# A change to a kernel

A Trainium2 kernel in raw Bass. Each change is traced through the code before it is run; then its result is given, and at the end why.

## The inputs

From the reference program:

~~~python
kernel_name = 'mk_flamingo_gated_d1_seqx_r4_b375f2'
~~~

The reference program's inputs, by name, type and shape:

~~~text
x: float32 [4, 512, 512]
ctx_1024: float32 [4, 512, 256]
g_xattn: float32 [1]
g_ffn: float32 [1]
L0_xattn_in_proj_w: float32 [512, 256]
L0_xattn_conv_w: float32 [512, 4]
L0_xattn_conv_b: float32 [512]
L0_xattn_x_proj_w: float32 [48, 512]
L0_xattn_dt_proj_w: float32 [512, 16]
L0_xattn_dt_proj_b: float32 [512]
L0_xattn_A_log: float32 [512, 16]
L0_xattn_D: float32 [512]
L0_ffn_W1: float32 [7, 512, 512]
L0_ffn_Wg: float32 [7, 512, 512]
L0_ffn_W2: float32 [7, 512, 512]
L0_ffn_Ws1: float32 [512, 512]
L0_ffn_Wsg: float32 [512, 512]
L0_ffn_Ws2: float32 [512, 512]
L0_ffn_gate_w: float32 [512, 7]
L0_ffn_gate_b: float32 [7]
L0_ffn_biases: float32 [7]
~~~

## The kernel

This version passes the check below. Parts that the changes do not touch are left out, as marked.

~~~python
from contextlib import ExitStack
import concourse.bass as bass
from concourse import mybir
F32 = mybir.dt.float32
F32R = mybir.dt.float32r
ALU = mybir.AluOpType
ACT = mybir.ActivationFunctionType
AX_X = mybir.AxisListType.X
P = 128
NAMES = ["x", "ctxT", "g_xattn", "g_ffn", "in_wT", "conv_w", "conv_b", "xproj_wT", "dt_wT", "dt_b", "A_log", "D",
         "W1", "Wg", "W2", "Ws1", "Wsg", "Ws2", "gate_w", "gate_b", "biases", "ident", "earlier"]
def gated_block(nc, t, out):
    NB, L, DI = t["x"].shape
    DM = t["ctxT"].shape[1]
    NE = t["W1"].shape[0]
    DS = t["A_log"].shape[1]
    DC = t["conv_w"].shape[1]
    DR = t["dt_wT"].shape[0]
    XP = DR + 2 * DS
    TOP_K = 3
    EPS = 1e-5
    T = DI // P
    KM = DM // P
    STEPS = NE + 1
# ... lines 25 to 28 left out
    split_dram = nc.dram_tensor("split_scratch", (STEPS, 3, P, T, 2 * DI), F32, kind="Internal").ap()
    with ExitStack() as ctx:
        def sb(name, shape, dt=F32):
            return ctx.enter_context(nc.sbuf_tensor(name, shape, dt))
        def sem(name):
            return ctx.enter_context(nc.semaphore(name))
        in_w = sb("in_w", [P, KM, DI])
        xproj_w = sb("xproj_w", [P, T, XP])
        dt_w = sb("dt_w", [DR, DI])
        conv_w = sb("conv_w", [P, T, DC])
# ... lines 39 to 49 stand in the diff
        gw_raw = sb("gw_raw", [P, T, NE])
        gw_hi = sb("gw_hi", [P, T, P], F32R)
# ... lines 52 to 54 left out
        ident = sb("ident", [P, P])
# ... lines 56 to 58 left out
        delta = sb("delta", [P, T, L])
        y_rows = sb("y_rows", [P, T, DI])
        z2 = sb("z2", [P, T, L])
        x1 = z2
        x_rows = delta
# ... lines 64 to 67 left out
        dA = [sb(f"dA{i}", [P, T, L]) for i in range(2)]
# ... lines 69 to 77 left out
        h_tmp = [sb(f"h_tmp{i}", [P, L]) for i in range(2)]
# ... lines 79 to 83 left out
        lmax = sb("lmax", [P, T])
        probs = sb("probs", [P, T, NE])
# ... lines 86 to 92 stand in the diff
        ps_h1 = [ctx.enter_context(nc.psum_tensor(f"ps_h1{i}", [P, L], F32)) for i in range(2)]
        ps_hg = ctx.enter_context(nc.psum_tensor("ps_hg", [P, L], F32))
        ps_y = [ctx.enter_context(nc.psum_tensor(f"ps_y{i}", [P, L], F32)) for i in range(3)]
        ps_mid = [ctx.enter_context(nc.psum_tensor(f"ps_mid{i}", [P, L], F32)) for i in range(2)] + [ps_y[2]]
        conv_ps = [ps_h1[0], ps_h1[1], ps_hg, ps_y[0]]
        first_y = conv_ps
# ... lines 99 to 101 left out
        setup_v = sem("setup_v")
        setup_a = sem("setup_a")
# ... lines 104 to 117 left out
        raw_ld1 = sem("raw_ld1")
        raw_ld2 = sem("raw_ld2")
# ... lines 120 to 126 stand in the diff
        ln_ready = sem("ln_ready")
        carry1 = sem("carry1")
# ... lines 129 to 131 left out
        du_ready = sem("du_ready")
        zstat = sem("zstat")
        zvar = sem("zvar")
        mv_done = sem("mv_done")
        zrstd = sem("zrstd")
        zn_ready = sem("zn_ready")
        zt_ready = sem("zt_ready")
        zero_done = sem("zero_done")
        da_ready = sem("da_ready")
        bmul_done = sem("bmul_done")
        scan_done = sem("scan_done")
        y_ready = sem("y_ready")
# ... lines 144 to 151 left out
        r_exp = sem("r_exp")
        coef_ready = sem("coef_ready")
# ... lines 154 to 160 stand in the diff
        y_done = sem("y_done")
        acc_done = sem("acc_done")
# ... lines 163 to 176 left out
        mid_read = [sem(f"mid_read{i}") for i in range(3)]
# ... lines 178 to 183 left out
        def some(count):
            return not (isinstance(count, int) and count <= 0)
# ... lines 186 to 193 left out
        def conv_in(m, et):
            return dA[0][:, et, :] if some(m) else conv_ps[et][:]
        def bcast(a, n):
            return a.rearrange("(a n) -> a n", a=1).broadcast_to([P, n])
        FRONT = ["xproj", "init0", "dt0", "init1", "dt1", "ccols", "dt2", "init2", "dt3", "init3", "z0", "z1", "z2", "z3"]
        FIRST_FRONT = ["xproj", "dt0", "dt1", "dt2", "dt3", "ccols", "z0", "z1", "z2", "z3"]
# ... lines 200 to 204 left out
        def mid(m, place):
            if not some(m):
                bank = FIRST_BANKS[place]
                return bank, FIRST_BANKS[:place].count(bank)
            return place % 2, 1 + place // 2 + MID_FIRST[place % 2] + MID_TURN // 2 * (m - 1)
        def taken(m, place):
            bank, before = mid(m, place)
            return mid_read[bank], before + 1
# ... lines 213 to 216 left out
        def front_place(m, name):
            return front_names(m).index(name)
# ... lines 219 to 223 left out
        def _(sp):
# ... lines 225 to 238 left out
            def load_xin(m):
                sp.wait_ge(scan_done, 2 * (DS * m - 1))
                sp.dma_start(dA[0][:], xin_dram[bass.ds(m, 1)].rearrange("a p t l -> p (a t) l")).then_inc(xin_ld, 16)
            def load_x(m):
                if some(m):
                    sp.wait_ge(scan_done, 2 * DS * m)
                sp.dma_start(dA[1][:], t["x"][bass.ds(m, 1)].rearrange("a (i p) d -> p (a i) d", p=P)).then_inc(xz_ld, 16)
# ... lines 246 to 248 left out
            def store_xd(m):
                sp.wait_ge(*taken(m, front_place(m, "xproj")))
# ... lines 251 to 282 left out
            def fetch_part(w, b, e, j):
# ... lines 284 to 290 left out
                sp.wait_ge(split_st[w][j], 16 * STEPS)
# ... lines 292 to 385 left out
            for i in range(T):
                sp.wait_ge(acc_done, T * (STEPS * NB - 1) + i + 1)
# ... lines 388 to 390 left out
        def _(pe):
# ... lines 392 to 417 left out
            def mid_free(bank, before):
                if some(before):
                    pe.wait_ge(mid_read[bank], before)
            def front(m, *names):
                for name in names:
# ... lines 423 to 425 left out
                    if kind == "xproj":
                        for et in range(T):
                            pe.wait_ge(u_ready, T * m + et + 1)
                            mm = pe.matmul(ps[0:XP, :], xproj_w[:, et, :], u[:, et, :], start=et == 0, stop=et == T - 1)
                    elif kind == "init":
                        for et in range(T):
                            mm = pe.matmul(ps[:, et * P:(et + 1) * P], u[:, et, i * P:(i + 1) * P], diag_D[:, et, :],
                                           start=True, stop=True)
                    elif kind == "dt":
                        pe.wait_ge(*taken(m, front_place(m, "xproj")))
                        mm = pe.matmul(ps[:], dt_w[:, i * P:(i + 1) * P], xdbl[0:DR, :], start=True, stop=True)
                    elif kind == "ccols":
                        pe.wait_ge(*taken(m, front_place(m, "xproj")))
                        for i in range(T):
                            mm = pe.matmul(ps[:, i * DS:(i + 1) * DS], xdbl[0:XP, i * P:(i + 1) * P],
                                           ident[0:XP, XP - DS:XP], start=True, stop=True)
                    else:
                        pe.wait_ge(zn_ready, T * (m + 1))
                        for et in range(T):
                            mm = pe.transpose(ps[:, et * P:(et + 1) * P], dA[1][:, et, i * P:(i + 1) * P], ident[:])
                    mm.then_inc(mid_done[bank], 1)
            def first_init(i):
                for et in range(T):
                    mm = pe.matmul(first_y[i][:, et * P:(et + 1) * P], u[:, et, i * P:(i + 1) * P], diag_D[:, et, :],
                                   start=et == 0, stop=False)
                mm.then_inc(init_done, 1)
            def first_add(n, i):
                pe.wait_ge(*taken(0, sum_place(0, n, i)))
                pe.matmul(first_y[i][:], ident[:], y_rows[:, i, :], start=False, stop=n == DS - 1).then_inc(first_sum, 1)
            def state_to_rows(m, n, i):
                bank, before = mid(m, sum_place(m, n, i))
                pe.wait_ge(scan_done, 2 * (DS * m + n + 1))
                mid_free(bank, before)
                for et in range(T):
                    mm = pe.transpose(ps_mid[bank][:, et * P:(et + 1) * P], st[n % 2][:, et, i * P:(i + 1) * P], ident[:])
                mm.then_inc(mid_done[bank], 1)
            def x2_to_columns(m):
                for i in range(T):
                    pe.wait_ge(x2_ready, T * m + i + 1)
                    if i < T // 2:
                        bank, before = mid(m, column_place(m, i))
                        ps, done = ps_mid[bank], mid_done[bank]
                        mid_free(bank, before)
# ... lines 469 to 475 stand in the diff
            def router_columns(b):
                bank, before = mid_router(b, 0)
                mid_free(bank, before)
                for k in range(T):
                    mm = three_passes(ps_mid[bank][:], [gw_hi[:, k, :], gw_lo[:, k, :]], [x_hi[:, k, :], x_lo[:, k, :]],
                                      ((0, 0), (0, 1), (1, 0)), k == 0, k == T - 1)
                mm.then_inc(mid_done[bank], 1)
            def router_rows(b):
                bank, before = mid_router(b, 1)
                pe.wait_ge(mid_read[0], mid_router(b, 0)[1] + 1)
                mid_free(bank, before)
                for i in range(T):
                    mm = pe.matmul(ps_mid[bank][:, i * 8:i * 8 + NE], logits_T[:, i * P:(i + 1) * P], ident[0:NE, 0:NE],
                                   start=True, stop=True)
                mm.then_inc(mid_done[bank], 1)
            def weights_ready(w, step, j):
                if isinstance(step, int) and step < STEPS:
# ... lines 493 to 495 left out
                else:
                    pe.wait_ge(split_ld[w][j], 16 * (step - STEPS + 1))
# ... lines 498 to 504 stand in the diff
                if j >= 1:
                    pe.wait_ge(h_made, T * step + j)
# ... lines 507 to 512 left out
            def down_high(step, tiles):
                for j in range(T):
                    pe.wait_ge(hh_ready, T * step + j + 1)
                    weights_ready(2, step, j)
                    for i in tiles:
                        three_passes(ps_y[i % 3][:], [h_hi[:, j, i * P:(i + 1) * P]], [half(2, j, 0), half(2, j, 1)],
                                     ((0, 0), (0, 1)), j == 0, False)
            def down_low(step, tiles):
                for i in tiles:
# ... lines 522 to 526 left out
            def step_(step, between=lambda g: None, before_down=None):
                for j in range(T):
                    up(step, j)
                    between(2 * j)
                    gate(step, j)
                    between(2 * j + 1)
                if some(step):
                    pe.wait_ge(acc_done, T * step)
                down_high(step, (0, 1))
                between(2 * T)
                down_low(step, (0, 1))
                between(2 * T + 1)
                down_high(step, (2,))
                down_low(step, (2,))
                between(2 * T + 2)
# ... lines 542 to 544 left out
                between(2 * T + 3)
            def shared_step(b, m=None):
                def between(g):
                    if g == 1:
                        router_columns(b)
                    if g == 3:
                        router_rows(b)
                    if m is not None:
                        front(m, *{5: ("xproj", "init0"), 6: ("dt0", "init1"), 7: ("dt1", "ccols"), 8: ("dt2", "init2"),
                                   9: ("dt3", "init3"), 10: ("z0", "z1")}.get(g, ()))
                pe.wait_ge(col_read, T // 2 * (b + 1))
                step_(STEPS * b, between)
            def state_sums(m, first):
                def between(g):
                    n = first + g // T
                    if 0 <= n < DS:
                        state_to_rows(m, n, g % T)
                    if first == DS - 1 and g == 2 * T + 2:
                        x2_to_columns(m)
                return between
            def batch(b, m):
                shared_step(b, m)
                step_(STEPS * b + 1, lambda g: front(m, *{4: ("z2",), 5: ("z3",)}.get(g, ())))
                for e in range(2, NE):
                    step_(STEPS * b + e, state_sums(m, 3 * (e - 2)))
                step_(STEPS * b + NE, state_sums(m, DS - 1))
            pe.wait_ge(setup_v, 1)
            keep_warm(WARM_START, ps_h1[0])
            pe.wait_ge(in_w_ld, 16)
            pe.wait_ge(ctx_ld, 16)
            for et in range(T):
                in_proj(0, et)
# ... lines 577 to 583 stand in the diff
            for i in range(T):
                first_init(i)
# ... lines 586 to 588 left out
            front(0, "z1", "z2", "z3")
            for et in range(AHEAD):
                in_proj(2, et)
            for n in range(DS):
# ... lines 593 to 603 left out
                first_add(n, 0)
                state_to_rows(0, n, 3)
# ... lines 606 to 612 stand in the diff
            with pe.Fori(1, NB - 1) as b:
                batch(b, b + 1)
            shared_step(NB - 1)
            with pe.Fori(1, STEPS) as e:
                step_(STEPS * (NB - 1) + e)
        @block.scalar
        def _(act):
            first = [
                (conv_w[:], t["conv_w"].rearrange("(t p) c -> p t c", p=P)),
                (conv_b[:], t["conv_b"]),
            ]
# ... lines 624 to 630 stand in the diff
            def front_conv(m, tiles=range(T)):
                if some(m):
                    act.wait_ge(bmul_done, 2 * DS * m)
                if some(m):
                    act.wait_ge(xin_ld, 16 * m)
                for et in tiles:
                    if not some(m):
# ... lines 638 to 659 stand in the diff
                bank, before = mid(m, front_place(m, f"init{i}"))
                act.wait_ge(mid_done[bank], before + 1)
                act.activation(y_rows[:, i, :], ps_mid[bank][:], ACT.Copy).then_inc(mid_read[bank], 1)
            def front_xd(m):
                bank, before = mid(m, front_place(m, "xproj"))
                act.wait_ge(mid_done[bank], before + 1)
                if some(m):
                    act.wait_ge(xd_st, 16 * m)
                act.activation(xdbl[:], ps_mid[bank][0:XP, :], ACT.Copy).then_inc(mid_read[bank], 1)
            def front_ccols(m):
                bank, before = mid(m, front_place(m, "ccols"))
                act.wait_ge(mid_done[bank], before + 1)
                ps = ps_mid[bank][:, 0:T * DS].rearrange("p (t n) -> p t n", t=T)
                act.activation(c_cols[:], ps, ACT.Copy).then_inc(mid_read[bank], 1)
            def front_dt(m, et):
                if et == 0:
                    act.wait_ge(u_ready, T * (m + 1))
                bank, before = mid(m, front_place(m, f"dt{et}"))
                act.wait_ge(mid_done[bank], before + 1)
                act.activation(dA[0][:, et, :], ps_mid[bank][:], ACT.Abs, bias=dt_b[:, et:et + 1]).then_inc(dt_read, 1)
                act.activation(delta[:, et, :], ps_mid[bank][:], ACT.Relu, bias=dt_b[:, et:et + 1]).then_inc(mid_read[bank], 1)
                act.wait_ge(dt_read, T * m + et + 1)
                act.activation(dA[0][:, et, :], dA[0][:, et, :], ACT.Exp, scale=-1.0).then_inc(e_ready, 1)
            def front_ln(m, tiles):
                if 0 in tiles:
                    if some(m):
                        act.wait_ge(xh_ready, T * m)
                for et in tiles:
                    act.wait_ge(e_ready, T * m + et + 1)
                    act.activation(st[0][:, et, :], dA[0][:, et, :], ACT.Ln, bias=ones[:, 0:1]).then_inc(ln_ready, 1)
            def decay(m, n, et):
# ... lines 691 to 693 left out
                if et % 2 == 0 and some(DS * m + n - 1):
                    act.wait_ge(scan_done, 2 * (DS * m + n - 2) + et // 2 + 1)
                act.activation(dA[odd][:, et, 1:L], delta[:, et, 1:L], ACT.Exp,
                               scale=neg_A[:, et, n:n + 1]).then_inc(da_ready, 1)
            def decays(m, first, last):
                for q in range(first, last):
                    if q < T * DS:
                        decay(m, q // T, q % T)
            def first_scale(n, i):
# ... lines 703 to 706 left out
                act.activation(y_rows[:, i, :], ps_mid[bank][:], ACT.Copy, scale=c_cols[:, i, n:n + 1]).then_inc(mid_read[bank], 1)
            def stage(m, et):
                bank, q = stage_bank(m, et)[0], T * (m - 1) + et
                if q >= 2:
                    act.wait_ge(xin_st[et % 2], 16 * (q // 2))
                act.wait_ge(inproj_done, T * m + et + 1)
                act.activation(staged[et % 2], bank[:], ACT.Copy).then_inc(in_staged, 1)
                act.wait_ge(in_staged, q + 1)
                act.dma_start(xin_dram[m][:, et, :], staged[et % 2]).then_inc(xin_st[et % 2], 16)
            def x_high(m):
                for i in range(T):
                    if i < T // 2:
                        bank, before = mid(m, column_place(m, i))
                        act.wait_ge(mid_done[bank], before + 1)
                        ps = ps_mid[bank]
                    else:
                        act.wait_ge(col_done, T // 2 * m + i - T // 2 + 1)
                        ps = ps_h1[i % 2]
                    ps = ps[:].rearrange("p (k l) -> p k l", k=T)
                    act.activation(x_hi[:, :, i * P:(i + 1) * P], ps, ACT.Copy).then_inc(xh_ready, 1)
            def router_exp(b):
                act.wait_ge(r_sub, b + 1)
                act.activation(probs[:], logits[:], ACT.Exp).then_inc(r_exp, 1)
            def router_columns(b):
# ... lines 731 to 733 left out
                act.activation(logits_T[:], ps_mid[bank][0:NE, :], ACT.Copy).then_inc(mid_read[bank], 1)
            def router_rows(b):
                bank, before = mid_router(b, 1)
                act.wait_ge(mid_done[bank], before + 1)
                if some(b):
                    act.wait_ge(r_exp, b)
                ps = ps_mid[bank][:, 0:8 * T].rearrange("p (i e) -> p i e", e=8)[:, :, 0:NE]
                act.activation(logits[:], ps, ACT.Copy).then_inc(mid_read[bank], 1)
            def split_hi(step, w, name, j):
                act.wait_ge(raw_ld[w], 16 * (step + 1))
                if some(step):
                    act.wait_ge(split_st[w][j], 16 * step)
                sel = (slice(None), slice(None), slice(j * P, (j + 1) * P)) if w < 2 else (slice(None), j)
                act.activation(half(w, j, 0), w_raw[w][sel], ACT.Copy).then_inc(name, 1)
            def up(step, between=None, split=True, after=None):
                for j in range(T):
# ... lines 750 to 756 stand in the diff
                        between(j)
                    act.wait_ge(h_made, T * step + j + 1)
                    act.activation(h_hi[:, j, :], h_tmp[j % 2][:], ACT.Copy).then_inc(hh_ready, 1)
                    if split:
                        split_hi(step + 1, 1, wgh, j)
                    if after:
                        after(j)
            def split_down(step, tiles=range(T)):
                for j in tiles:
# ... lines 766 to 769 left out
            def first_round(step):
                return isinstance(step, int) and step < STEPS
            def shared_step(b, m=None):
                def between(j):
# ... lines 774 to 787 stand in the diff
                    if j == 2:
                        front_xd(m)
                        front_init(m, 0)
                    if j == 3:
                        front_dt(m, 1)
                        front_ccols(m)
                        for et in range(2, T):
# ... lines 795 to 819 stand in the diff
                    x_high(0)
                    front_conv(m)
                shared_step(b, m)
# ... lines 823 to 856 stand in the diff
                front_dt(0, et)
            front_ccols(0)
# ... lines 859 to 868 stand in the diff
                decays(0, T * (n + 2), T * (n + 2) + 2)
                for i in range(T):
                    first_scale(n, i)
                decays(0, T * (n + 2) + 2, T * (n + 3))
# ... lines 873 to 875 left out
                if n % 2 and q < 2 * T:
                    stage(2 + q // T, q % T)
            for b in range(NB - 1):
                batch(b, b + 1)
# ... lines 880 to 885 stand in the diff
        def _(dve):
            def front_conv(m, taps):
                for k in taps:
                    back_ = DC - 1 - k
                    for et in range(T):
# ... lines 891 to 894 left out
                        dve.scalar_tensor_tensor(out=u[:, et, back_:L], in0=conv_in(m, et)[:, 0:L - back_],
                                                 scalar=conv_w[:, et, k:k + 1], in1=u[:, et, back_:L],
                                                 op0=ALU.mult, op1=ALU.add).then_inc(conv_done, 1)
            def first_conv(et):
                for k in range(DC - 1):
# ... lines 900 to 902 left out
                    else:
                        dve.wait_ge(conv_done, (DC - 1) * et + k)
# ... lines 905 to 924 stand in the diff
                for i in range(T):
                    last = dve.bn_aggr(mv[:, i, :], bn[:, i, :])
                last.then_inc(mv_done, 1)
                dve.wait_ge(mv_done, 2 * m + (1 if stat_done is zstat else 2))
                dve.tensor_scalar(var_eps[:], mv[:, :, 1], EPS, None, ALU.add).then_inc(var_done, 1)
            def front_z_stats(m, tiles):
                dve.wait_ge(xz_ld, 16 * (m + 1))
                for i in tiles:
                    dve.bn_stats(bn[:, i, :], dA[1][:, i, :]).then_inc(zstat, 1)
            def front_zn(m):
                dve.wait_ge(zrstd, m + 1)
# ... lines 936 to 947 stand in the diff
                else:
                    dve.wait_ge(delta_ready, T * (m + 1))
                dve.memset(dA[odd][:, :, 0:1], 0.0).then_inc(zero_done, 1)
            def front_carry(m, tiles):
                for et in tiles:
                    dve.wait_ge(e_ready, T * m + et + 1)
                    dve.tensor_scalar(st[1][:, et, :], dA[0][:, et, :], 1.0, None, ALU.add).then_inc(carry1, 1)
                for et in tiles:
                    dve.wait_ge(carry1, T * m + et + 1)
                    dve.scalar_tensor_tensor(out=st[1][:, et, :], in0=st[1][:, et, :], scalar=-1.0, in1=dA[0][:, et, :],
                                             op0=ALU.add, op1=ALU.subtract).then_inc(carry2, 1)
                for et in tiles:
                    dve.wait_ge(carry2, T * m + et + 1)
                    dve.wait_ge(*taken(m, front_place(m, f"dt{et}")))
                    dve.tensor_tensor(delta[:, et, :], delta[:, et, :], st[1][:, et, :], ALU.subtract).then_inc(carry3, 1)
            def front_delta(m):
                for et in range(T):
                    dve.wait_ge(ln_ready, T * m + et + 1)
                    dve.wait_ge(carry3, T * m + et + 1)
                    dve.tensor_tensor(delta[:, et, :], delta[:, et, :], st[0][:, et, :], ALU.add).then_inc(delta_ready, 1)
                front_zero(m, 0)
            def front_du(m):
                dve.wait_ge(delta_ready, T * (m + 1))
                if some(m):
                    dve.wait_ge(*taken(m, front_place(m, "init3")))
# ... lines 973 to 980 stand in the diff
                if h == 0:
                    dve.wait_ge(bc_ld[odd], 16 * (DS // RING * m + n // RING + 1))
                    dve.wait_ge(du_ready, m + 1)
                dve.tensor_tensor(st[odd][:, two], u[:, two],
                                  b_all[odd][:].rearrange("p (a l) -> p a l", a=1).broadcast_to([P, 2, L]),
                                  ALU.mult).then_inc(bmul_done, 1)
            def scan(m, n, h):
# ... lines 988 to 990 left out
                flat = [v[odd][:, 2 * h:2 * h + 2].rearrange("p t l -> p (t l)") for v in (dA, st)]
                dve.tensor_tensor_scan(flat[1], flat[0], flat[1], 0.0, ALU.mult, ALU.add).then_inc(scan_done, 1)
            def sum_rows(m, n, i):
                bank, before = mid(m, sum_place(m, n, i))
                dve.wait_ge(mid_done[bank], before + 1)
                dve.scalar_tensor_tensor(out=y_rows[:, i, :], in0=ps_mid[bank][:], scalar=c_cols[:, i, n:n + 1],
                                         in1=y_rows[:, i, :], op0=ALU.mult, op1=ALU.add).then_inc(mid_read[bank], 1)
            def slot(m, n, r):
# ... lines 999 to 1003 left out
                if n < DS:
# ... lines 1005 to 1018 stand in the diff
                for i in tiles:
                    dve.wait_ge(y_ready, T * m + i + 1)
                    dve.tensor_tensor(x1[:, i, :], y_rows[:, i, :], x_rows[:, i, :], ALU.add).then_inc(x1_ready, 1)
                for i in tiles:
                    dve.wait_ge(x1_ready, T * m + i + 1)
                    dve.bn_stats(bn[:, i, :], x1[:, i, :]).then_inc(x2stat, 1)
            def make_x2(m):
                dve.wait_ge(x2rstd, m + 1)
                for i in range(T):
                    dve.tensor_scalar(st[0][:, i, :], x1[:, i, :], mv[:, i, 0:1], rstd[:, i:i + 1],
                                      ALU.subtract, ALU.mult).then_inc(x2_ready, 1)
            def x_low(m):
                for i in range(T):
                    if i < T // 2:
                        bank, before = mid(m, column_place(m, i))
                        ps, read = ps_mid[bank], mid_read[bank]
                    else:
                        ps, read = ps_h1[i % 2], col_read
# ... lines 1037 to 1040 left out
            def router(m, part):
                links = 12
                first = 6
                done = [first if part else 0]
                def link(ins):
                    done[0] += 1
                    ins.then_inc(r_chain, 1)
                    dve.wait_ge(r_chain, links * m + done[0])
                def over(v):
                    return v.rearrange("p (t a) -> p t a", a=1).broadcast_to([P, T, NE])
                gb = gate_b[:].rearrange("p (a e) -> p a e", a=1).broadcast_to([P, T, NE])
                bb = biases[:].rearrange("p (a e) -> p a e", a=1).broadcast_to([P, T, NE])
                if part == 0:
                    dve.wait_ge(mid_read[1], mid_router(m, 1)[1] + 1)
                    link(dve.tensor_tensor(logits[:], logits[:], gb, ALU.add))
                    link(dve.tensor_reduce(lmax[:], logits[:], AX_X, ALU.max))
                    dve.tensor_tensor(logits[:], logits[:], over(lmax[:]), ALU.subtract).then_inc(r_sub, 1)
                    dve.wait_ge(r_exp, m + 1)
                    link(dve.tensor_reduce(psum_[:], probs[:], AX_X, ALU.add))
                    link(dve.reciprocal(psum_[:], psum_[:]))
                    link(dve.tensor_tensor(probs[:], probs[:], over(psum_[:]), ALU.mult))
                    link(dve.tensor_tensor(biased[:], probs[:], bb, ALU.add))
                    assert done[0] == first
                    return
                mine = biased[:].rearrange("p t (e a) -> p t e a", a=1).broadcast_to([P, T, NE, NE])
                other = biased[:].rearrange("p t (a e) -> p t a e", a=1).broadcast_to([P, T, NE, NE])
                tie = earlier[:].rearrange("p (a e) f -> p a e f", a=1).broadcast_to([P, T, NE, NE])
                for i in range(T):
                    dve.tensor_tensor(eq[:, i], other[:, i], mine[:, i], ALU.is_equal)
                    last = dve.tensor_tensor(gt[:, i], other[:, i], mine[:, i], ALU.is_gt)
                link(last)
                for i in range(T):
                    last = dve.tensor_tensor(eq[:, i], eq[:, i], tie[:, i], ALU.mult)
                link(last)
                link(dve.tensor_tensor(gt, gt, eq, ALU.add))
                link(dve.tensor_reduce(rank[:], gt, AX_X, ALU.add))
                link(dve.scalar_tensor_tensor(out=coef[:], in0=rank[:], scalar=float(TOP_K), in1=probs[:],
                                              op0=ALU.is_lt, op1=ALU.mult))
# ... lines 1079 to 1085 stand in the diff
            def step_(step, e, between=lambda p: None):
# ... lines 1087 to 1104 stand in the diff
                between(2 * T)
                add_out(0)
                between(2 * T + 1)
                add_out(1)
                between(2 * T + 2)
                add_out(2)
                between(2 * T + 3)
                add_out(3)
            dve.memset(ones[:], 1.0)
            dve.memset(gw_hi[:].bitcast(F32), 0.0)
            dve.memset(gw_lo[:].bitcast(F32), 0.0)
            dve.memset(minus_half[:], -0.5).then_inc(setup_v, 1)
# ... lines 1117 to 1142 stand in the diff
            front_delta(0)
# ... lines 1144 to 1152 stand in the diff
                if n >= 2:
                    bank, before = mid(0, sum_place(0, n - 2, T - 1))
# ... lines 1155 to 1165 left out
            def batch(b, m):
                if b == 0:
                    x_low(0)
                def shared(p):
                    late = 2 if b == 0 else 0
                    if late and p < late:
# ... lines 1172 to 1185 stand in the diff
                        front_carry(m, (2, 3))
                    if p == 11:
# ... lines 1188 to 1201 stand in the diff
                def last(p):
                    slot(m, DS + p // T, p % T) if p <= T else None
# ... lines 1204 to 1217 left out
                step_(STEPS * b, None, shared)
                step_(STEPS * b + 1, 0, first_routed)
                for e in range(2, NE):
                    step_(STEPS * b + e, e - 1, lambda p: slot(m, 3 * (e - 2) + 1 + p // T, p % T))
                step_(STEPS * b + NE, NE - 1, last)
# ... lines 1223 to 1226 left out
            step_(STEPS * (NB - 1), None)
            router(NB - 1, 0)
            router(NB - 1, 1)
            with dve.Fori(0, NE) as e:
                step_(STEPS * (NB - 1) + e + 1, e)
        @block.gpsimd
        def _(pool):
# ... lines 1234 to 1241 left out
            def h_low(step, j):
                pool.wait_ge(hh_ready, T * step + j + 1)
                pool.tensor_tensor(h_lo[:, j, :], h_tmp[j % 2][:], h_hi[:, j, :].bitcast(F32),
# ... lines 1245 to 1277 left out
            pool.wait_ge(setup_v, 1)
# ... lines 1279 to 1310 left out
~~~

## The check

Each version is built for the chip and then run in the instruction-level simulator with its race detector on. The run must end, and the outputs must be finite and agree with the reference within bounds. A version can fail by a data race, a semaphore race, a deadlock, NaN or inf, wrong values, a read of memory that it has not written, or a refusal by the build. The simulator fills memory that was never written with NaN and refuses most reads of bytes that still belong to an earlier tile.

## Change 1, to the kernel above

~~~diff
--- before.py
+++ after.py
@@ -39,11 +39,10 @@
         conv_b = sb("conv_b", [P, T])
         dt_b = sb("dt_b", [P, T])
         neg_A = sb("neg_A", [P, T, DS])
-        half_D = sb("half_D", [P, T])
+        D_col = sb("D_col", [P, T])
         gates = sb("gates", [P, 2])
         gate_tanh = sb("gate_tanh", [P, 2])
-        half_tgf = sb("half_tgf", [P, 1])
-        half_tgx = sb("half_tgx", [P, 1])
+        tgx, tgf = gate_tanh[:, 0:1], gate_tanh[:, 1:2]
         diag_D = sb("diag_D", [P, T, P])
         ones = sb("ones", [P, 1])
         minus_half = sb("minus_half", [P, T])
@@ -86,7 +85,7 @@
         psum_ = sb("psum_", [P, T])
         biased = sb("biased", [P, T, NE])
         pause = sb("pause", [P, 1])
-        first_act = sb("first_act", [P, 1])
+        table_out = sb("table_out", [P, 1])
         rank = sb("rank", [P, T, NE])
         coef = sb("coef", [P, T, NE])
         next_ctxT = acc[:, 0:KM]
@@ -120,7 +119,7 @@
         inproj_done = sem("inproj_done")
         tap0_done = sem("tap0_done")
         conv_done = sem("conv_done")
-        ut_done = sem("ut_done")
+        table_in = sem("table_in")
         u_ready = sem("u_ready")
         dt_read = sem("dt_read")
         e_ready = sem("e_ready")
@@ -154,7 +153,6 @@
         h1_done = sem("h1_done")
         hg_done = sem("hg_done")
         t_done = sem("t_done")
-        m_done = sem("m_done")
         h_made = sem("h_made")
         hh_ready = sem("hh_ready")
         hl_ready = sem("hl_ready")
@@ -469,7 +467,7 @@
                     else:
                         ps, done = ps_h1[i % 2], col_done
                         if some(m):
-                            pe.wait_ge(m_done, T * STEPS * m)
+                            pe.wait_ge(t_done, T * STEPS * m)
                     for k in range(T):
                         mm = pe.transpose(ps[:, k * P:(k + 1) * P], st[0][:, i, k * P:(k + 1) * P], ident[:])
                     mm.then_inc(done, 1)
@@ -498,7 +496,7 @@
             def up(step, j):
                 weights_ready(0, step, j)
                 if j >= 2:
-                    pe.wait_ge(m_done, T * step + j - 1)
+                    pe.wait_ge(t_done, T * step + j - 1)
                 product(ps_h1[j % 2], 0, j).then_inc(h1_done, 1)
             def gate(step, j):
                 weights_ready(1, step, j)
@@ -577,7 +575,6 @@
             for et in range(2):
                 in_proj(1, et)
             pe.wait_ge(const_ld, 16 * NCONST)
-            pe.wait_ge(setup_v, 2)
             keep_warm(WARM_CONV, ps_mid[0])
             front(0, "xproj", "dt0", "dt1", "dt2", "dt3", "ccols")
             pe.wait_ge(setup_a, 2 + T)
@@ -606,7 +603,7 @@
                 for i in range(1, T):
                     first_add(n, i)
             pe.wait_ge(in_staged, T * (NB - 1))
-            pe.wait_ge(setup_v, 8)
+            pe.wait_ge(setup_v, 4)
             keep_warm(WARM_NORM, ps_y[1])
             x2_to_columns(0)
             batch(0, 1)
@@ -624,7 +621,7 @@
             small = [
                 (xproj_w[:], t["xproj_wT"].rearrange("(t p) c -> p t c", p=P)),
                 (dt_w[:], t["dt_wT"]),
-                (half_D[:], t["D"]),
+                (D_col[:], t["D"]),
                 (gates[:, 0:1], bcast(t["g_xattn"], 1)),
                 (gates[:, 1:2], bcast(t["g_ffn"], 1)),
             ]
@@ -638,22 +635,25 @@
                         act.wait_ge(inproj_done, et + 1)
                     act.activation(u[:, et, :], conv_in(m, et), ACT.Identity, bias=conv_b[:, et:et + 1],
                                    scale=conv_w[:, et, DC - 1:DC]).then_inc(tap0_done, 1)
-            def front_tanh(m, tiles=range(T)):
-                if some(m):
-                    act.wait_ge(scan_done, 2 * DS * m)
+            def table(func):
+                if loads:
+                    act.wait_ge(table_in, len(loads))
+                loads.append(func)
+                act.activation(table_out[:], ones[:], func).then_inc(table_in, 1)
+            def front_silu(m, tiles=range(T)):
                 for et in tiles:
                     if some(m):
                         act.wait_ge(conv_done, T * (DC - 1) * m + T * (DC - 2) + et + 1)
                     else:
                         act.wait_ge(conv_done, (DC - 1) * (et + 1))
-                    act.activation(dA[0][:, et, :], u[:, et, :], ACT.Tanh, scale=0.5).then_inc(ut_done, 1)
+                    act.activation(u[:, et, :], u[:, et, :], ACT.Silu).then_inc(u_ready, 1)
             def front_z(m, tiles):
                 if some(m):
                     act.wait_ge(acc_done, T * (STEPS * (m - 1) + 1))
                 for i in tiles:
                     bank, before = mid(m, front_place(m, f"z{i}"))
                     act.wait_ge(mid_done[bank], before + 1)
-                    act.activation(z2[:, i, :], ps_mid[bank][:], ACT.Tanh, scale=0.5).then_inc(zt_ready, 1)
+                    act.activation(z2[:, i, :], ps_mid[bank][:], ACT.Silu).then_inc(mid_read[bank], 1)
             def front_init(m, i):
                 if i == 0 and some(m):
                     act.wait_ge(x1_ready, T * m)
@@ -750,7 +750,7 @@
                     act.wait_ge(h1_done, T * step + j + 1)
                     if j >= 2:
                         act.wait_ge(hl_ready, T * step + j - 1)
-                    act.activation(h_tmp[j % 2][:], ps_h1[j % 2][:], ACT.Tanh, scale=0.5).then_inc(t_done, 1)
+                    act.activation(h_tmp[j % 2][:], ps_h1[j % 2][:], ACT.Silu).then_inc(t_done, 1)
                     if split:
                         split_hi(step + 1, 0, w1h, j)
                     if between:
@@ -774,14 +774,15 @@
                     if j == 3 and m is not None:
                         front_dt(m, 0)
                         front_init(m, 1)
+                        router_exp(b)
                 def after(j):
                     if j == 0:
                         if some(b) and m is not None:
-                            front_tanh(m)
+                            front_silu(m)
                         router_columns(b)
                     if j == 1:
                         if b == 0:
-                            front_tanh(m)
+                            front_silu(m)
                         router_rows(b)
                     if m is None:
                         return
@@ -795,25 +796,34 @@
                             front_dt(m, et)
                             front_init(m, et)
                         front_ln(m, range(T))
+                        table(ACT.Silu)
                 up(STEPS * b, between, first_round(STEPS * b), after)
                 if first_round(STEPS * b):
                     down(STEPS * b)
-            def routed_step(step, after=None):
-                up(step, None, first_round(step + 1), after)
+            def routed_step(step, after=None, between=None):
+                up(step, between, first_round(step + 1), after)
                 if first_round(step + 1):
                     down(step)
             def batch(b, m):
                 def first_routed(j):
                     if j == 0:
-                        router_exp(b)
                         front_z(m, (0, 1))
-                    if j == 1:
-                        decays(m, 0, 2)
                     if j == 2:
                         front_z(m, (2, 3))
-                        decays(m, 2, T)
                     if j == 3:
-                        decays(m, T, 2 * T)
+                        table(ACT.Exp)
+                        decays(m, 0, 2 * T)
+                        table(ACT.Silu)
+                def second(j):
+                    if j == 0:
+                        table(ACT.Exp)
+                        decays(m, ahead, ahead + T)
+                        table(ACT.Silu)
+                def third(j):
+                    if j == T - 1 and ahead + T < T * DS:
+                        table(ACT.Exp)
+                        decays(m, ahead + T, ahead + 3 * T)
+                        table(ACT.Silu)
                 if some(b):
                     store_out(b - 1)
                 else:
@@ -823,34 +833,34 @@
                 routed_step(STEPS * b + 1, first_routed)
                 for e in range(2, NE):
                     ahead = T * (3 * (e - 2) + 2)
-                    routed_step(STEPS * b + e, lambda j: decays(m, ahead + 3 * j, ahead + 3 * (j + 1)))
+                    routed_step(STEPS * b + e, third, second)
                 routed_step(STEPS * b + NE, lambda j: front_conv(m + 1) if j == T - 1 and m + 1 < NB else None)
                 x_high(m)
             def store_out(b):
                 act.wait_ge(acc_done, T * STEPS * (b + 1))
                 act.dma_start(out[bass.ds(b, 1)].rearrange("a (i p) d -> p (a i) d", p=P), acc[:]).then_inc(out_st, 16)
+            loads = []
             act.dma_start(in_w[:], t["in_wT"].rearrange("(k p) e -> p k e", p=P)).then_inc(in_w_ld, 16)
             for dst, src in first:
                 act.dma_start(dst, src).then_inc(conv_ld, 16)
             for dst, src in small:
                 act.dma_start(dst, src).then_inc(const_ld, 16)
             act.wait_ge(setup_v, 1)
-            act.activation(first_act[:], ones[:], ACT.Tanh)
+            table(ACT.Silu)
             act.wait_ge(conv_ld, 16 * NCONV)
             front_conv(0, (0, 1))
-            front_tanh(0, (0,))
+            front_silu(0, (0,))
             front_conv(0, (2,))
-            front_tanh(0, (1,))
+            front_silu(0, (1,))
             front_conv(0, (3,))
             act.wait_ge(const_ld, 16 * NCONST)
             act.activation(gate_tanh[:], gates[:], ACT.Tanh).then_inc(setup_a, 1)
+            front_silu(0, (2,))
+            stage(1, 0)
+            front_silu(0, (3,))
             act.activation(neg_A[:], neg_A[:], ACT.Exp).then_inc(setup_a, 1)
-            front_tanh(0, (2,))
-            stage(1, 0)
-            front_tanh(0, (3,))
-            act.wait_ge(setup_v, 3)
             for et in range(T):
-                act.activation(diag_D[:, et, :], ident[:], ACT.Copy, scale=half_D[:, et:et + 1]).then_inc(setup_a, 1)
+                act.activation(diag_D[:, et, :], ident[:], ACT.Copy, scale=D_col[:, et:et + 1]).then_inc(setup_a, 1)
             front_xd(0)
             stage(1, 1)
             for et in range(T):
@@ -859,10 +869,9 @@
             front_ln(0, range(T))
             decays(0, 0, T)
             stage(1, 2)
-            front_z(0, (0, 1))
+            decays(0, T, 2 * T)
             stage(1, 3)
-            front_z(0, (2, 3))
-            decays(0, T, 2 * T)
+            front_z(0, range(T))
             for et in range(AHEAD):
                 stage(2, et)
             for n in range(DS):
@@ -880,6 +889,7 @@
             store_out(NB - 2)
             shared_step(NB - 1)
             router_exp(NB - 1)
+            table(ACT.Silu)
             with act.Fori(1, STEPS) as e:
                 up(STEPS * (NB - 1) + e, split=False)
         @block.vector
@@ -905,20 +915,11 @@
                     dve.scalar_tensor_tensor(out=u[:, et, back_:L], in0=conv_in(0, et)[:, 0:L - back_],
                                              scalar=conv_w[:, et, k:k + 1], in1=u[:, et, back_:L],
                                              op0=ALU.mult, op1=ALU.add).then_inc(conv_done, 1)
-            def first_silu(et):
-                dve.wait_ge(ut_done, et + 1)
-                dve.scalar_tensor_tensor(out=u[:, et, :], in0=dA[0][:, et, :], scalar=1.0, in1=u[:, et, :],
-                                         op0=ALU.add, op1=ALU.mult).then_inc(u_ready, 1)
             def first_low(w, j):
                 hi, lo = ((w1h, w1l), (wgh, wgl), (w2h, w2l))[w]
                 raw = w_raw[w][:, :, j * P:(j + 1) * P] if w < 2 else w_raw[w][:, j]
                 dve.wait_ge(hi, j + 1)
                 dve.tensor_tensor(half(w, j, 1), raw, half(w, j, 0).bitcast(F32), ALU.subtract).then_inc(lo, 1)
-            def front_silu(m):
-                for et in range(T):
-                    dve.wait_ge(ut_done, T * m + et + 1)
-                    dve.scalar_tensor_tensor(out=u[:, et, :], in0=dA[0][:, et, :], scalar=1.0, in1=u[:, et, :],
-                                             op0=ALU.add, op1=ALU.mult).then_inc(u_ready, 1)
             def mean_and_var(m, stat_done, var_done):
                 dve.wait_ge(stat_done, T * (m + 1))
                 dve.memset(pause[:], 0.0)
@@ -936,12 +937,6 @@
                 for i in range(T):
                     dve.tensor_scalar(dA[1][:, i, :], dA[1][:, i, :], mv[:, i, 0:1], rstd[:, i:i + 1],
                                       ALU.subtract, ALU.mult).then_inc(zn_ready, 1)
-            def front_z2(m, tiles):
-                for i in tiles:
-                    bank, before = mid(m, front_place(m, f"z{i}"))
-                    dve.wait_ge(zt_ready, T * m + i + 1)
-                    dve.scalar_tensor_tensor(out=z2[:, i, :], in0=z2[:, i, :], scalar=1.0, in1=ps_mid[bank][:],
-                                             op0=ALU.add, op1=ALU.mult).then_inc(mid_read[bank], 1)
             def front_zero(m, odd):
                 if odd:
                     dve.wait_ge(zero_done, 2 * m + 1)
@@ -973,8 +968,7 @@
                 else:
                     dve.wait_ge(init_done, T)
                 dve.wait_ge(*taken(m, front_place(m, "xproj")))
-                dve.scalar_tensor_tensor(out=u[:], in0=delta[:], scalar=0.5, in1=u[:],
-                                         op0=ALU.mult, op1=ALU.mult).then_inc(du_ready, 1)
+                dve.tensor_tensor(u[:], delta[:], u[:], ALU.mult).then_inc(du_ready, 1)
             def bmul(m, n, h):
                 N, odd = DS * m + n, n % 2
                 two = slice(2 * h, 2 * h + 2)
@@ -1005,14 +999,16 @@
                     (bmul if r % 2 == 0 else scan)(m, n, r // 2)
             def first_make_y():
                 for i in range(T):
+                    dve.wait_ge(*taken(0, front_place(0, f"z{i}")))
                     dve.wait_ge(first_sum, T * (DS - 1) + i + 1)
-                    dve.scalar_tensor_tensor(out=y_rows[:, i, :], in0=first_y[i][:], scalar=half_tgx[:, 0:1],
+                    dve.scalar_tensor_tensor(out=y_rows[:, i, :], in0=first_y[i][:], scalar=tgx,
                                              in1=z2[:, i, :], op0=ALU.mult, op1=ALU.mult).then_inc(y_ready, 1)
             def make_y(m, tiles):
                 for i in tiles:
                     bank, before = mid(m, sum_place(m, DS - 1, i))
                     dve.wait_ge(mid_read[bank], before + 1)
-                    dve.scalar_tensor_tensor(out=y_rows[:, i, :], in0=y_rows[:, i, :], scalar=half_tgx[:, 0:1],
+                    dve.wait_ge(*taken(m, front_place(m, f"z{i}")))
+                    dve.scalar_tensor_tensor(out=y_rows[:, i, :], in0=y_rows[:, i, :], scalar=tgx,
                                              in1=z2[:, i, :], op0=ALU.mult, op1=ALU.mult).then_inc(y_ready, 1)
             def residual(m, tiles):
                 dve.wait_ge(xres_ld, 16 * (m + 1))
@@ -1079,7 +1075,7 @@
                 link(dve.tensor_reduce(psum_[:], coef[:], AX_X, ALU.add))
                 dve.reciprocal(psum_[:], psum_[:]).then_inc(coef_ready, 1)
                 dve.wait_ge(coef_ready, 2 * m + 1)
-                dve.scalar_tensor_tensor(out=coef[:], in0=coef[:], scalar=half_tgf[:, 0:1], in1=over(psum_[:]),
+                dve.scalar_tensor_tensor(out=coef[:], in0=coef[:], scalar=tgf, in1=over(psum_[:]),
                                          op0=ALU.mult, op1=ALU.mult).then_inc(coef_ready, 1)
                 dve.wait_ge(coef_ready, 2 * m + 2)
                 assert done[0] == links
@@ -1087,18 +1083,15 @@
                 def add_out(i):
                     dve.wait_ge(y_done, T * step + i + 1)
                     if e is None:
-                        scale, before = half_tgf[:, 0:1], x1
+                        scale, before = tgf, x1
                     else:
                         dve.wait_ge(acc_done, T * step + i)
                         scale, before = coef[:, i, bass.ds(e, 1)], acc
                     dve.scalar_tensor_tensor(out=acc[:, i, :], in0=ps_y[i % 3][:], scalar=scale, in1=before[:, i, :],
                                              op0=ALU.mult, op1=ALU.add).then_inc(acc_done, 1)
                 for j in range(T):
+                    between(2 * j)
                     dve.wait_ge(t_done, T * step + j + 1)
-                    dve.scalar_tensor_tensor(out=h_tmp[j % 2][:], in0=h_tmp[j % 2][:], scalar=1.0, in1=ps_h1[j % 2][:],
-                                             op0=ALU.add, op1=ALU.mult).then_inc(m_done, 1)
-                    between(2 * j)
-                    dve.wait_ge(m_done, T * step + j + 1)
                     dve.wait_ge(hg_done, T * step + j + 1)
                     dve.tensor_tensor(h_tmp[j % 2][:], h_tmp[j % 2][:], ps_hg[:], ALU.mult).then_inc(h_made, 1)
                     between(2 * j + 1)
@@ -1117,26 +1110,17 @@
             first_conv(0)
             first_conv(1)
             dve.wait_ge(const_ld, 16 * NCONST)
-            dve.wait_ge(setup_v, 1)
-            dve.tensor_scalar(xproj_w[:], xproj_w[:], 0.5, None, ALU.mult).then_inc(setup_v, 1)
-            dve.tensor_scalar(half_D[:], half_D[:], 0.5, None, ALU.mult).then_inc(setup_v, 1)
-            first_silu(0)
             first_conv(2)
-            first_silu(1)
             first_conv(3)
-            first_silu(2)
-            first_silu(3)
             front_z_stats(0, range(T))
             mean_and_var(0, zstat, zvar)
             dve.wait_ge(warm, WARM_START + WARM_CONV)
             dve.tensor_copy(gw_hi[:, :, 0:NE], gw_raw[:]).then_inc(setup_v, 1)
-            dve.wait_ge(setup_v, 4)
+            dve.wait_ge(setup_v, 2)
             dve.tensor_tensor(gw_lo[:, :, 0:NE], gw_raw[:], gw_hi[:, :, 0:NE].bitcast(F32), ALU.subtract).then_inc(setup_v, 1)
             dve.wait_ge(setup_a, 2)
-            dve.tensor_scalar(half_tgf[:], gate_tanh[:, 1:2], 0.5, None, ALU.mult).then_inc(setup_v, 1)
             dve.tensor_scalar(neg_A[:], neg_A[:], -1.0, None, ALU.mult).then_inc(setup_v, 1)
-            dve.tensor_scalar(half_tgx[:], gate_tanh[:, 0:1], 0.5, None, ALU.mult).then_inc(setup_v, 1)
-            dve.wait_ge(setup_v, 8)
+            dve.wait_ge(setup_v, 4)
             front_zn(0)
             front_carry(0, (0, 1))
             front_carry(0, (2, 3))
@@ -1144,9 +1128,7 @@
             front_du(0)
             bmul(0, 0, 0)
             bmul(0, 0, 1)
-            front_z2(0, (0, 1))
             scan(0, 0, 0)
-            front_z2(0, (2, 3))
             front_zero(0, 1)
             scan(0, 0, 1)
             for n in range(1, DS):
@@ -1172,14 +1154,14 @@
                         front_conv(m, (p,))
                     if p == late:
                         front_conv(m, (DC - 2,))
-                    if p == late + 1:
-                        front_silu(m)
                     if p == late + 2:
                         front_z_stats(m, range(T))
                     if p == late + 3:
                         mean_and_var(m, zstat, zvar)
                     if p == late + 5:
                         front_zn(m)
+                    if p == 7:
+                        router(b, 0)
                     if p == 8:
                         front_carry(m, (0, 1))
                     if p == 10:
@@ -1188,14 +1170,9 @@
                         front_delta(m)
                         front_du(m)
                 def first_routed(p):
-                    if p == 1:
-                        router(b, 0)
                     if p == 3:
-                        front_z2(m, (0, 1))
+                        router(b, 1)
                     if p == 5:
-                        router(b, 1)
-                    if p == 7:
-                        front_z2(m, (2, 3))
                         front_zero(m, 1)
                     if p >= 2 * T:
                         slot(m, 0, p % T)
~~~

### Trace

1. The hunks, in order.
 - half_D becomes D_col; half_tgf and half_tgx become the views tgx and tgf of gate_tanh.
 - first_act becomes table_out; ut_done gives way to table_in; m_done goes.
 - PE: x2_to_columns and up wait on t_done instead of m_done; the setup_v 2 wait goes; setup_v 8 becomes 4.
 - ACT: table() is added; front_tanh becomes front_silu, in place on u; front_z writes Silu to z2 and increments mid_read; up uses Silu into h_tmp.
 - ACT order: router_exp moves into the shared step; the decays move; the batch-0 start is reordered.
 - DVE: first_silu, front_silu, front_z2, the h_tmp multiply, the 0.5 scalings and the half gates go; du is a plain product; make_y gains z waits; the router calls move; front_zero(m, 1) moves to p == 5.

2. Scale factors. Before, u was 2·silu, undone by 0.5 on xproj_w, on D and in du. z2 was 2·silu, undone by half_tgx, and h was 2·silu, undone by half_tgf. All three factors and all their halvings go together. The values agree.

3. setup_v now counts the memset (1), gw_hi (2), gw_lo (3) and neg_A (4). DVE waits for 2 before gw_lo and for 4 afterwards; PE waits for 4. setup_a is still gate_tanh, neg_A, then T diag_D, so `dve.wait_ge(setup_a, 2)` covers tgx and tgf. D_col comes by DMA, and `act.wait_ge(const_ld, 16 * NCONST)` stands before diag_D. PE keeps its own const_ld wait for xproj_w. The counts match.

4. ps_h1 reuse: does t_done suffice? Its only reader is now the ACT Silu, which increments t_done. For j = 2, `pe.wait_ge(t_done, T * step + j - 1)` asks for T·step+1, the Silu of j = 0 on bank 0. For j = 3 it asks for T·step+2. DVE reads only h_tmp and ps_hg, so each bank is free when it is reused.

5. front_silu drops the wait on scan_done 2·DS·m. That wait guarded a write of dA[0], and the new write goes to u. For m = 0, conv_done of (DC-1)(et+1) matches first_conv's order. For m ≥ 1, T(DC-1)m+T(DC-2)+et+1 is the last tap of that et. The later Abs into dA[0] follows `act.wait_ge(u_ready, T * (m + 1))`, which follows all the conv reads.

6. Can router_exp in the shared step hang? ACT at j = 3 waits for r_sub before it makes h_hi. DVE reaches router(b, 0) at p = 7, after h_made of j = 3, which needs t_done (already given) and hg_done of j = 3. PE's gate(3) follows front's dt0 and init1 at g = 6. Those need xproj's reading (ACT, after j = 2) and free banks. dt1 at g = 7 needs dt0's reading, which ACT does before router_exp. No cycle is found.

7. table(): `act.wait_ge(table_in, len(loads))` asks for the previous increment on the same engine. Calls are unrolled by Python's range, and the last stands before the Fori. `ones` is covered by setup_v 1. Silu is a listed ScalarE function.

8. The removed front_z2 was also a DVE wait on zt_ready, hence on the z transposes reading dA[1]. Who now guards writes to dA[1]? Take m ≥ 1 first. decays(m, 0, 2T) stands at j == 3, after front_z (2, 3) at j == 2 on ACT, so every z mid_done has been awaited. front_zero(m, 1) at p = 5 writes column 0, which only z0 reads (columns 0 to 127). z0 was issued in the shared step, before the gate(2) of step 1 whose hg_done DVE awaited, and the Trainium skill's TensorE page says matmuls complete in program order. Steady state is covered.

9. Now m = 0. PE runs first_init, then three hidden lines, then `front(0, "z1", "z2", "z3")`. Each z reads `dA[1][:, et, i * P:(i + 1) * P]`. ACT previously ran front_z (0, 1), stage(1, 3), front_z (2, 3), and only then `decays(0, T, 2 * T)`. Now ACT runs decays(0, 0, T), stage(1, 2), `decays(0, T, 2 * T)`, stage(1, 3), `front_z(0, range(T))`.

10. decays(0, T, 2T) calls decay(0, 1, et), which writes `dA[odd][:, et, 1:L]`. For n = 1 this is dA[1], as front_zero(m, 1) and scan's odd indexing agree. Is there a wait on PE's z transposes? `some(DS * m + n - 1)` is some(0), false, so the printed scan_done wait is absent. Lines 691 to 693 are hidden.

11. Could an indirect order exist? delta_ready comes from DVE after front_zn and the dt readings, and DVE no longer waits on any z. stage(1, 2) awaits inproj_done T+3 = 7. PE issues in_proj(2, ...) only after z1 to z3, and batch 1's projections are counted before those, so an inproj_done of 7 can be met before z1 runs. The first z of each bank can only need the earlier dt or ccols readings, which ACT has already done. Nothing printed orders z1, z2 or z3 before the ACT Exp into dA[1].

12. Banks make it sharper. Four z tiles have at most the three entries of ps_mid, so at least two share a bank, and the later can only be written after the earlier is read by front_z(0). That read is now behind decays(0, T, 2T) on ACT. So one transpose would even read decays in place of the normalised rows. A hidden decay wait on all z would instead block ACT before it frees that bank. No hidden wait for all z in decay makes this order right.

13. A second place at m = 0: `front_zero(0, 1)` follows scan(0, 0, 0) with only zero_done 1 awaited. It writes column 0 of dA[1], which z0 reads. DVE has awaited init_done T, but z0 may come after first_init; its line is hidden, so this stays possible only.

14. The new waits in first_make_y and make_y name each z's own mid_read turn, so z2 is written before DVE reads it. The z2/x1 alias keeps its acc_done wait. These close.

15. Weighing: the batch-0 reorder leaves ACT's n = 1 decays not ordered after all of PE's z transposes on dA[1] on every schedule. The clobbered tile would also give wrong values, but the race detector should speak first. The forecast is a data race on dA[1] during the first batch's front.

Verdict before the run: it fails with a data race (chance of passing: 5 in 100).

### Result

The version failed with a data race.

~~~text
RaceCondition: Single-core race (core 0)
WRITE(dA1) without proper synchronization with prior op READ(dA1) which is PE instruction #55, but this WRITE is only synchronized with PE instructions through #54.
Prior Instruction I-1329 :  PE Matmult wait:S[zn_ready]>=4 out=[dt.float32@ps_mid0_set:[[512, 128], [1, 128]]] in=[dt.float32@ident_set:[[128, 128], [1, 128]], dt.float32@dA1_set:[[2048, 128], [1, 128]]] start_tensor_calc=True stop_tensor_calc=True is_transpose=True tile_size=(128, 128) tile_position=(0, 0) 
Current Instruction I-9086 : DVE Memset wait:S[zero_done]>=1 out=[dt.float32@dA1_set:[[2048, 128], [512, 4]]] mode=Const constant=0  update:S[zero_done]++1
~~~

## Trying a fix

Step 13 found it: I-9086 is `front_zero(0, 1)`, waiting only for `zero_done` 1; I-1329, PE #55, waits for `zn_ready` 4 and reads `dA1`, in z0. DVE needs z0's `mid_read` turn; steps 9 to 12's Exp must follow all of `front_z`.

~~~diff
--- before.py
+++ after.py
@@ -870,7 +870,8 @@
             decays(0, 0, T)
             stage(1, 2)
+            front_z(0, (0, 1))
+            stage(1, 3)
+            front_z(0, (2, 3))
             decays(0, T, 2 * T)
-            stage(1, 3)
-            front_z(0, range(T))
             for et in range(AHEAD):
                 stage(2, et)
@@ -1130,4 +1131,5 @@
             bmul(0, 0, 1)
             scan(0, 0, 0)
+            dve.wait_ge(*taken(0, front_place(0, "z0")))
             front_zero(0, 1)
             scan(0, 0, 1)
~~~

z0's Silu increments `mid_read` after awaiting its transposes, so the memset follows every read of column 0. ACT awaits all four z tiles before the n = 1 Exp, in the passing kernel's order with `stage`. DVE formerly awaited all four tiles here, so waiting for z0 should not deadlock. The router move and the new decay order, unproved by this stopped run, could still hide a second fault. Chance of passing: 80 in 100.

The patched version passed the check.

The patched version passed, though not on a chip. The run confirms that z0's reading orders the memset after the reported transpose. It does not show whether the `front_z` and `decays` reorder was needed, since no run tested it alone. The case for that reorder rests on left-out lines: 423 to 425, where `front` would wait for its bank, and 691 to 693, where `decay` may wait. The patch cures the fault; it gives up one part of the change's new batch-0 ACT order: the n = 1 decays no longer stand ahead of `front_z`. `zt_ready` is left without a printed use.

## Why change 1 failed

A write needs an ordering after an earlier read of the same bytes by another engine. The Trainium skill's overview says that the engines run independently and that unsynchronised access to the same memory is a real hazard, so a chip is exposed too; not run. Before the change, both `front_z2` calls stood ahead of the memset, and their `zt_ready` waits followed each z's `mid_done`.

The trace in hindsight. The forecast was right, but the pair it ranked first is not the reported one. Step 13 has the reported pair, held as "possible only"; step 8 names the root, the deleted `front_z2` waits, but clears only m ≥ 1; steps 9 to 12 follow a different loss, ACT's reorder of `front_z` behind the decays. Step 11 is false in "DVE no longer waits on any z": `first_make_y` awaits every z's reading, though only after the scans. Step 15 blames "ACT's n = 1 decays"; the message names the DVE memset. Its "on every schedule", and step 11's count of batch 1's projections, rest on left-out lines. Step 4's "Its only reader is now the ACT Silu" holds for the products of `up` alone: `x_high` and `x_low` also read `ps_h1`, and PE's `col_read` wait before the shared step stands in the printed code unchanged. The result settles step 13's doubt; it does not show the Exp race, which the patched version's reorder removes anyway.

To carry over. When a change deletes a compute block, list the waits inside it and find every later access that relied on them, here the small column memset of a buffer another engine still reads.
